# A change to a kernel

A Trainium2 kernel in raw Bass. Each change is traced through the code before it is run; then its result is given, and at the end why.

## The inputs

The reference program's inputs, by name, type and shape:

~~~text
x: float32 [8, 256, 128]
ctx_1024: float32 [8, 64, 128]
mask_SxS2_if1: int32 [256, 64]
mask_BxS2_bk0: bool [8, 64]
L0_xattn_w_sim: float32 [384]
L0_xattn_b_sim: float32 [1]
L0_xattn_W_qv: float32 [512, 128]
L0_xattn_b_qv: float32 [128]
L0_ffn_gate_w: float32 [128, 8]
L0_ffn_gate_b: float32 [8]
L0_ffn_w1: float32 [8, 128, 512]
L0_ffn_b1: float32 [8, 512]
L0_ffn_w2: float32 [8, 512, 128]
L0_ffn_b2: float32 [8, 128]
L1_xattn_Wq: float32 [128, 128]
L1_xattn_bq: float32 [128]
L1_xattn_Wk: float32 [128, 128]
L1_xattn_bk: float32 [128]
L1_xattn_Wv: float32 [128, 128]
L1_xattn_bv: float32 [128]
L1_xattn_Wo: float32 [128, 128]
L1_xattn_bo: float32 [128]
L1_ffn_bn_gamma: float32 [128]
L1_ffn_bn_beta: float32 [128]
L1_ffn_w_q: float32 [2048, 128]
L1_ffn_keys_p: float32 [8, 32, 2, 128]
L1_ffn_down: float32 [8192, 128]
L1_ffn_up: float32 [8192, 128]
L2_xattn_q_w: float32 [128, 128]
L2_xattn_q_b: float32 [128]
L2_xattn_kv_w: float32 [128, 256]
L2_xattn_kv_b: float32 [256]
L2_xattn_proj_w: float32 [128, 128]
L2_xattn_proj_b: float32 [128]
L2_ffn_router_w0: float32 [128, 32]
L2_ffn_wg0: float32 [32, 128, 64]
L2_ffn_wu0: float32 [32, 128, 64]
L2_ffn_wd0: float32 [32, 64, 128]
L2_ffn_router_w1: float32 [128, 32]
L2_ffn_wg1: float32 [32, 128, 64]
L2_ffn_wu1: float32 [32, 128, 64]
L2_ffn_wd1: float32 [32, 64, 128]
L3_xattn_Wq: float32 [128, 1024]
L3_xattn_bq: float32 [1024]
L3_xattn_Wk: float32 [128, 1024]
L3_xattn_bk: float32 [1024]
L3_xattn_Wv: float32 [128, 1024]
L3_xattn_bv: float32 [1024]
L3_xattn_Wo: float32 [1024, 128]
L3_xattn_bo: float32 [128]
L3_xattn_ln_gamma: float32 [128]
L3_xattn_ln_beta: float32 [128]
L3_ffn_gate_w: float32 [64, 128]
L3_ffn_gate_bias: float32 [64]
L3_ffn_We_gate: float32 [64, 128, 64]
L3_ffn_We_up: float32 [64, 128, 64]
L3_ffn_We_down: float32 [64, 64, 128]
L3_ffn_Ws_gate: float32 [128, 64]
L3_ffn_Ws_up: float32 [128, 64]
L3_ffn_Ws_down: float32 [64, 128]
~~~

## The kernel

This version passes the check below. Parts that the changes do not touch are left out, as marked.

~~~python
from contextlib import ExitStack
import concourse.bass as bass
from concourse import mybir
F32 = mybir.dt.float32
F32R = mybir.dt.float32r
BF16 = mybir.dt.bfloat16
I32 = mybir.dt.int32
U32 = mybir.dt.uint32
U8 = mybir.dt.uint8
ALU = mybir.AluOpType
ACT = mybir.ActivationFunctionType
AX = mybir.AxisListType
P = 128
D = 128
B, S, C = 8, 256, 64
# ... lines 16 to 26 left out
E2, E3, FH = 32, 64, 64
# ... lines 28 to 68 left out
NROWS = _place(ROWS, [("b_qv", D), ("bo1", D), ("bo2", D), ("bo3", D), ("ln_gamma", D), ("ln_beta", D),
                      ("gate_b", E0), ("gate_bias", E3), ("b_sim", 1)])
class Core:
    def __init__(self, nc, ctx, dram):
# ... lines 73 to 91 left out
        self.iota = sb("iota", [P, E2])
        self.before = sb("before", [P, G3 * G3])
        self.gates = sb("gates", [P, 2 * E2 + E3])
# ... lines 95 to 101 left out
        self.PS = ctx.enter_context(nc.psum_tensor("PS", [P, 8, BLK], F32))
        self.PB = self.PS[:].bitcast(BF16)
    def rounded(self, name, region, at, width, partitions=P):
# ... lines 105 to 131 left out
        self.xn_ready = k.sem(f"{name}_xn_ready")
        self.xt_turned = k.sem(f"{name}_xt_turned")
        self.xt_ready = k.sem(f"{name}_xt_ready")
def count_tile(dve, k, src, t, added, n, paced):
    dve.wait_ge(added, n)
    if paced is not None and not isinstance(n, int):
        dve.sem_inc(paced, 1)
    return dve.bn_stats(k.stats[:, t, :], src[:, t, :])
def norm_vector(dve, k, nm, own, loaded=None, between=None):
    st, mom = k.stats, k.mom
    mean2, dif, m2, difsq, var, mean, std, rstd = (mom[:, j, :] for j in range(8))
    if not nm.counted:
        for t in range(NT):
            if loaded and t % TPB == 0:
                dve.wait_ge(loaded[t // TPB], 16)
            own.mark(dve.bn_stats(st[:, t, :], nm.src[:, t, :]))
        own.wait()
    own.mark(dve.tensor_tensor(mean2, st[:, :, 1], st[:, :, 4], ALU.add))
    own.mark(dve.tensor_tensor(dif, st[:, :, 1], st[:, :, 4], ALU.subtract))
    own.settle(dve.tensor_tensor(m2, st[:, :, 2], st[:, :, 5], ALU.add))
    own.mark(dve.tensor_scalar(mean, mean2, 0.5, None, ALU.mult))
    own.settle(dve.scalar_tensor_tensor(difsq, dif, D / 4.0, dif, ALU.mult, ALU.mult))
    dve.tensor_tensor(var, difsq, m2, ALU.add).then_inc(nm.var_ready, 1)
    if between:
        between()
    dve.wait_ge(nm.std_ready, 1)
    own.settle(dve.reciprocal(rstd, std))
    for t in range(NT):
        dve.tensor_scalar(k.XN[:, t, :], nm.src[:, t, :], mean[:, t:t + 1], rstd[:, t:t + 1],
                          ALU.subtract, ALU.mult).then_inc(nm.xn_ready, 1)
def norm_scalar(act, k, nm, first=None, high=None):
    act.wait_ge(nm.var_ready, 1)
    act.activation(k.mom[:, 6, :], k.mom[:, 4, :], ACT.Sqrt, bias=k.eps[:, 0:1],
                   scale=1.0 / D).then_inc(nm.std_ready, 1)
    if nm.turn:
        if first:
            first()
        for b in range(NB):
            act.wait_ge(nm.xt_turned, b + 1)
            act.activation(k.XT[:, bass.ts(b, BLK)], k.PS[:, b, :], ACT.Copy).then_inc(nm.xt_ready, 1)
            if high:
                high(act, b)
class SplitNorm(Norm):
    def __init__(self, k, name, src, region, at, counted=False):
        super().__init__(k, name, src, counted=counted)
        self.XH, self.XL = k.rounded(f"{name}_x_high", region, at, T), k.rounded(f"{name}_x_rest", "XN", 0, T)
        self.xh_ready, self.xl_ready = k.sem(f"{name}_xh_ready"), k.sem(f"{name}_xl_ready")
    def vector(self, dve, own):
        norm_vector(dve, self.k, self, own)
        for b in range(NB):
            dve.wait_ge(self.xh_ready, b + 1)
            dve.tensor_tensor(self.XL[:, bass.ts(b, BLK)], self.k.PS[:, b, :], self.XH[:, bass.ts(b, BLK)],
# ... lines 184 to 190 stand in the diff
        if t % TPB == TPB - 1:
            mm.then_inc(nm.xt_turned, 1)
            if behind and t >= TPB:
                behind(t // TPB - 1)
    if behind:
        behind(NB - 1)
def setup(k):
    nc, dram = k.nc, k.dram
    k.made, k.zeroed = k.lasting_sem("constants_made"), k.lasting_sem("zeroed")
    k.x_loaded = [k.lasting_sem(f"x_loaded{q}") for q in range(NB)]
    k.small_loaded, k.ctx_loaded = k.lasting_sem("small_loaded"), k.lasting_sem("ctx_loaded")
    k.l0x_loaded, k.l0f_loaded = k.lasting_sem("l0x_loaded"), k.lasting_sem("l0f_loaded")
    k.w1_loaded = k.lasting_sem("w1_loaded")
    k.att_loaded, k.keys_loaded = k.lasting_sem("att_loaded"), k.lasting_sem("keys_loaded")
    k.l2f_loaded, k.l3x_loaded = k.lasting_sem("l2f_loaded"), k.lasting_sem("l3x_loaded")
    k.l3f_loaded, k.l3d_loaded = k.lasting_sem("l3f_loaded"), k.lasting_sem("l3d_loaded")
    k.ctxK = k.RB[0:C, 0:B * D].rearrange("p (b d) -> p b d", b=B)
    k.Wqv = k.RB[:, 1024:1536].rearrange("p (c n) -> p c n", c=4)
    k.W1_0 = k.RA[:, 0:4096].rearrange("p (e f) -> p e f", e=E0)
    k.W2_0 = k.RA[:, 4096:8192].rearrange("p (e f n) -> p e f n", e=E0, f=K0)
    k.b2_0 = k.RA[0:E0, 8192:8320]
    k.gw0 = k.RA[:, 8320:8328]
    k.Wa = [k.RC[:, at:at + 512].rearrange("p (m n) -> p m n", m=4) for at in (6784, 7296)]
    k.mask1 = k.RC[:, 7808:7936].bitcast(I32).rearrange("p (j c) -> p j c", j=2)
    k.mask2 = k.RC[:, 7936:8064].bitcast(U8).rearrange("p (b c) -> p b c", b=B)
    k.masks = k.RC[:, 8064:8448].bitcast(BF16)
    k.mask1_add = k.masks[:, 0:2 * C].rearrange("p (j c) -> p j c", j=2)
    k.mask2_add = k.masks[:, 2 * C:(2 + B) * C].rearrange("p (b c) -> p b c", b=B)
    k.masks_made = k.lasting_sem("masks_made")
    with nc.Block() as block:
        @block.sync
        def _(sp):
            xv = dram["x"].rearrange("(t p) d -> p t d", p=P)
            for q in range(NB):
                sp.dma_start(k.X[:, 4 * q:4 * q + 4, :], xv[:, 4 * q:4 * q + 4, :]).then_inc(k.x_loaded[q], 16)
        @block.gpsimd
        def _(pool):
            own = Tally(pool, k.made)
            own.settle(pool.memset(k.identf[:], 0.0))
            own.settle(pool.affine_select(out=k.identf[:], in_=k.identf[:], compare_op=ALU.not_equal, fill=1.0,
                                          base=0, pattern=[[-1, P]], channel_multiplier=1))
def loads(sp, k):
    dram = k.dram
    sp.dma_start(k.ctxT[:], dram["ctxT"]).then_inc(k.ctx_loaded, 16)
    sp.dma_start(k.cols[:], dram["cols"]).then_inc(k.ctx_loaded, 16)
    sp.dma_start(k.rows[:], dram["rows"].broadcast_to([P, NROWS])).then_inc(k.small_loaded, 16)
    sp.dma_start(k.gates[:, 0:2 * E2], dram["router2"]).then_inc(k.small_loaded, 16)
    sp.dma_start(k.gates[:, 2 * E2:], dram["gw3"]).then_inc(k.small_loaded, 16)
    sp.dma_start(k.ctxK, dram["ctxK"]).then_inc(k.l0x_loaded, 16)
    sp.dma_start(k.Wqv, dram["Wqv"]).then_inc(k.l0x_loaded, 16)
    sp.dma_start(k.W1_0, dram["w1_0"]).then_inc(k.w1_loaded, 16)
    sp.dma_start(k.W2_0, dram["w2_0"]).then_inc(k.l0f_loaded, 16)
    sp.dma_start(k.b2_0, dram["b2_0"]).then_inc(k.l0f_loaded, 16)
    sp.dma_start(k.gw0, dram["gw0"]).then_inc(k.l0f_loaded, 16)
# ... lines 245 to 261 left out
def constants(pool, k, own):
    own.settle(pool.iota(k.iota[:], pattern=[[1, E2]], base=0, channel_multiplier=0,
# ... lines 264 to 311 left out
def keep_busy(pe, k, bank, times):
    for _ in range(times):
        pe.matmul(k.PS[:, bank, 0:P], k.identf[:], k.identf[:], start=True, stop=True)
def similarity_attention(k):
    nc, PS, RB = k.nc, k.PS, k.RB
    nm = Norm(k, "l0x", k.X)
# ... lines 318 to 353 left out
    with nc.Block() as block:
# ... lines 355 to 450 left out
        def _(pe):
            keep_busy(pe, k, HC, 16)
            norm_tensor(pe, k, nm)
# ... lines 454 to 461 left out
            keep_busy(pe, k, HC, 10)
# ... lines 463 to 466 left out
            keep_busy(pe, k, HC, 22)
# ... lines 468 to 521 left out
class Later(Split):
    def __init__(self, k, name, first, jobs, needs):
        super().__init__(k, name)
        self.first, self.jobs, self.needs = first, jobs, needs
# ... lines 526 to 528 left out
class Experts:
    GATE, UP, ACC, TURN = 0, 2, 6, 7
    def __init__(self, k, name, passes, func, nm, ring, later=None, parts=False):
        self.k, self.passes, self.func, self.parts = k, passes, func, parts
        self.nm, self.XH, self.XL, self.later = nm, nm.XH, nm.XL, later
# ... lines 534 to 546 left out
        self.out_added = k.sem(f"{name}_out_added")
        self.paced, self.paced_count = k.sem(f"{name}_paced"), k.sem(f"{name}_paced_count")
        self.K = len(passes[0])
        self.gates = 2 if passes[0][0].up is not None else 4
        self.M = [k.RW[:, bass.ts(1 + n, BLK)] for n in range(2)]
        self.OT = k.RW[:, bass.ts(3, BLK)]
        self.lag = 3
        self.even = self.K // 4 * 4
        self.HID, self.HIGH, self.REST = [], [], []
        high = k.rounded(f"{name}_hid_high", "RB", 0, 5 * BLK)
        rest = k.rounded(f"{name}_hid_rest", "RB", 5 * BLK, 5 * BLK)
        for c in range(self.K):
            slot = c % 4 if c < self.even else 4
            self.HID.append(k.RW[:, bass.ts(4 + slot if slot < 4 else 0, BLK)])
            self.HIGH.append(high[:, bass.ts(slot, BLK)])
            self.REST.append(rest[:, bass.ts(slot, BLK)])
        self.no, self.last, n = [], {}, -1
        for c, st in enumerate(passes[0]):
            n += st.spread is not None and st.fresh
            self.no.append(n)
            if st.spread is not None:
                self.last[n] = c
        self.KS = n + 1
    def job(self, j, i, g, c):
        return self.later.jobs(j, i, g, c) if self.later and 0 <= c < self.K else None
    def bank_user(self, j, c):
        if c >= 2 or known(j, 1):
            odd = self.K % 2 and c == 0
            return j * self.K + (0 if odd else c - 1)
        return None
    def gate_user(self, j, c):
        return self.bank_user(j, c) if self.gates == 2 else self.slot_user(j, c)
    def slot_user(self, j, c):
        if 4 <= c < self.even:
            return j * self.K + c - 3
        if known(j, 1):
            return j * self.K - self.K + (self.even - 3 + c if c < 4 else c + 1)
        return None
    def spread_steps(self):
        return [(g, i, c, n) for g, steps in enumerate(self.passes) for i in range(NB)
                for c, n in enumerate(self.no) if steps[c].spread is not None and steps[c].fresh]
    def blocks(self, eng, block):
        if self.parts:
            for g, steps in enumerate(self.passes):
                for i in range(NB):
                    block(g * NB + i, i, g, steps, steps if i else self.passes[max(g - 1, 0)])
            return
        for g, steps in enumerate(self.passes):
            before = self.passes[max(g - 1, 0)]
            block(g * NB, 0, g, steps, before)
            with eng.Fori(1, NB) as i:
                block(i + g * NB, i, g, steps, steps)
# ... lines 599 to 605 stand in the diff
        rows = slice(0, st.rows)
        product3(pe, PS[:, e.ACC, :], st.down, (e.HIGH[c][rows, :], e.REST[c][rows, :]),
                 start=(c == 0 and extra is None), stop=(c == K - 1)).then_inc(e.down_done, 1)
    def turn():
        for r in range(TPB):
            mm = pe.transpose(PS[:, e.TURN, bass.ts(r, P)], e.OT[:, bass.ts(r, P)], k.identf[:])
        mm.then_inc(e.out_turned, 1)
    def block(j, i, g, steps, before):
        first = isinstance(j, int) and j == 0
        if first:
            pe.wait_ge(e.nm.xl_ready, NB)
        if e.later and isinstance(i, int) and i == 0 and g > 0:
            e.later.need(pe, "pass", g)
        x = (e.XH[:, bass.ts(i, BLK)], e.XL[:, bass.ts(i, BLK)])
        for c, st in enumerate(steps):
            wait_user(pe, e.weighted, e.gate_user(j, c))
            if first and e.later:
                e.later.need(pe, "in", c)
            if st.rows < P:
                pe.sem_inc(e.paced, 1)
            product3(pe, PS[0:st.rows, e.GATE + c % e.gates, :], st.gate, x, True, True).then_inc(e.gate_ready, 1)
            if st.up is not None:
                wait_user(pe, e.multiplied, e.bank_user(j, c))
                if st.rows < P:
# ... lines 630 to 641 stand in the diff
                if c == e.lag and first and not e.parts:
                    pe.wait_ge(r.wt_ready, NB)
                if c == e.lag and extra is not None:
                    pe.sem_inc(e.paced, 1)
                    extra(pe, i)
                if first and e.later:
                    e.later.need(pe, "down", c - e.lag)
                down(j, c - e.lag, steps[c - e.lag])
            elif known(j, 1):
                down(j - 1, K - e.lag + c, before[K - e.lag + c])
            if c == e.lag + 1 and known(j, 1):
                turn()
    e.blocks(pe, block)
    last = len(e.passes) * NB - 1
    for c in range(K - e.lag, K):
        down(last, c, e.passes[-1][c])
    pe.wait_ge(e.acc_read, last + 1)
    turn()
def experts_scalar(act, e, r):
    PS, K = e.k.PS, e.K
    def copy_sum(blocks):
        act.wait_ge(e.down_done, blocks * K)
        act.activation(e.OT, PS[:, e.ACC, :], ACT.Copy).then_inc(e.acc_read, 1)
    def round_hidden(j, c, st):
        act.wait_ge(e.weighted, j * K + c + 1)
        wait_user(act, e.down_done, e.slot_user(j, c))
        act.activation(e.HIGH[c][0:st.rows, :], e.HID[c][0:st.rows, :], ACT.Copy).then_inc(e.rounded, 1)
    def block(j, i, g, steps, before):
        for c, st in enumerate(steps):
            if c == e.lag and known(j, 1):
                copy_sum(j)
            act.wait_ge(e.gate_ready, j * K + c + 1)
            gate = PS[0:st.rows, e.GATE + c % e.gates, :]
            act.activation(gate, gate, e.func, bias=st.bias).then_inc(e.acted, 1)
            if isinstance(j, int) and j == 0 and c == 1:
                if e.parts:
                    r.store(act, 0)
                else:
                    route_store(act, e.k, r)
            if e.parts and j + 1 < NB and c == r.STORED:
                r.store(act, j + 1)
            if c >= 1:
                round_hidden(j, c - 1, steps[c - 1])
            elif known(j, 1):
                round_hidden(j - 1, K - 1, before[K - 1])
            job = e.job(j, i, g, c)
            if job:
                e.later.round(act, job[1])
            job = e.job(j, i, g, c - 2)
            if job:
                e.later.finish(act, *job)
    e.blocks(act, block)
    round_hidden(len(e.passes) * NB - 1, K - 1, e.passes[-1][K - 1])
    copy_sum(len(e.passes) * NB)
def experts_vector(dve, e, count=True, late=None):
    k, PS, K = e.k, e.k.PS, e.K
# ... lines 698 to 706 left out
    def block(j, i, g, steps, before):
        for c, st in enumerate(steps):
# ... lines 709 to 726 left out
            dve.tensor_tensor(place(e.HID, c, st), factor, PS[rows, e.GATE + c % e.gates, :],
# ... lines 728 to 738 left out
def experts_sync(sp, e, r, between=None):
# ... lines 740 to 746 left out
    for at, (g, i, c, n) in enumerate(e.spread_steps()):
# ... lines 748 to 754 left out
        first, count = e.passes[g][c].spread
        rows = over(r.kept[first:first + count, bass.ts(i, BLK)], 0, P // count)
# ... lines 757 to 770 left out
class Route:
    LOGITS, TURN = 4, 4
    def __init__(self, k, name, experts, groups):
        self.k, self.E, self.G, self.R = k, experts, groups, NT * groups
        n = NT * groups * experts
        RB = k.RB
# ... lines 777 to 792 left out
def route_logits(pe, k, r, nm, gate, b):
    w = r.G * r.E
    pe.wait_ge(nm.xt_ready, b + 1)
    for t in range(TPB * b, TPB * (b + 1)):
        mm = pe.matmul(r.logits[:, bass.ts(t, w)], k.XT[:, bass.ts(t, P)], gate, start=True, stop=True)
    if b == NB - 1:
        mm.then_inc(r.logits_ready, 1)
# ... lines 800 to 819 left out
        own.settle(dve.tensor_reduce(r.z, r.W, AX.X, ALU.add))
    own.settle(dve.tensor_tensor(r.W, r.W, r.T1, ALU.mult))
    if renormalise:
        own.settle(dve.tensor_reduce(r.z, r.W, AX.X, ALU.add))
    own.settle(dve.reciprocal(r.rz, r.z))
    if not renormalise:
        own.settle(dve.tensor_scalar(r.rz, r.rz, 0.5, None, ALU.mult))
    dve.tensor_tensor(r.W, r.W, over(r.rz, 2, r.E), ALU.mult).then_inc(r.w_ready, 1)
def route_exp(act, r):
    act.wait_ge(r.shifted, 1)
    act.activation(r.W, r.W, ACT.Exp).then_inc(r.exped, 1)
def route_turn(pe, k, r):
    pe.wait_ge(r.w_ready, 1)
    for t in range(NT):
        w = r.W[:, bass.ts(t, r.G), :].rearrange("p r e -> p (r e)")
        mm = pe.transpose(k.PS[0:r.G * r.E, r.TURN + t // TPB, bass.ts(t % TPB, P)], w, k.identf[:])
        if t % TPB == TPB - 1:
            mm.then_inc(r.w_turned, 1)
def route_store(act, k, r):
    for q in range(NB):
        act.wait_ge(r.w_turned, q + 1)
        act.activation(r.WT[:, bass.ts(q, BLK)], k.PS[0:r.G * r.E, r.TURN + q, :], ACT.Copy).then_inc(r.wt_ready, 1)
def gelu_experts(k):
    nm, r = SplitNorm(k, "l0f", k.X, "RB", 8320, counted=True), Route(k, "l0f", E0, 1)
    w1, w2 = k.l0f_weights
    steps = [Step(w1.pair(c * P), None, w2.pair(c * P), bias=k.col("b1_0", c), spread=(c // K0, 1),
                  fresh=(c % K0 == 0))
             for c in range(E0 * K0)]
    ex = Experts(k, "l0f", [steps], ACT.Gelu, nm, ("RD", 0))
    vec = k.sem("l0f_vector")
    def bias2(pe, i):
        pe.matmul(k.PS[:, ex.ACC, :], k.b2_0, r.WT[:, bass.ts(i, BLK)], start=True, stop=False)
    with k.nc.Block() as block:
        @block.sync
        def _(sp):
            experts_sync(sp, ex, r)
        @block.gpsimd
        def _(pool):
            k.clear_last(pool)
            experts_gpsimd(pool, ex)
        @block.vector
        def _(dve):
            own = Tally(dve, vec)
            nm.vector(dve, own)
            route_top2(dve, k, r, own, k.row("gate_b"), renormalise=True)
            experts_vector(dve, ex)
        @block.scalar
        def _(act):
            norm_scalar(act, k, nm, high=nm.high)
            route_exp(act, r)
            act.preload_act_table(ex.func)
            experts_scalar(act, ex, r)
# ... lines 872 to 879 stand in the diff
    s = lambda what: k.sem(f"l{n}x_{what}")
    vec, gps, bv_loaded = s("vector"), s("gpsimd"), s("bv_loaded")
    v_ready, v_biased, v_placed, k_ready, k_placed = s("v_ready"), s("v_biased"), s("v_placed"), s("k_ready"), s("k_placed")
    bk_masked, q_ready, q_stored, biased = s("bk_masked"), s("q_ready"), s("q_stored"), s("biased")
    score_ready, shifted, exped, p_turned, p_stored = s("score_ready"), s("shifted"), s("exped"), s("p_turned"), s("p_stored")
    pv_ready, scaled, out_ready, out_added = s("pv_ready"), s("scaled"), s("out_ready"), s("out_added")
    wq, wk, wv, wo = (wa[:, m, :] for m in range(4))
    Kh = RB[:, 0:4096].rearrange("p (b h c) -> p b h c", b=B, h=H // 2)
    Kf = RB[:, 0:4096].rearrange("p (b m) -> p b m", b=B)
    V = RB[:, 4096:6144].rearrange("p (b t u e) -> p b t u e", b=B, t=4, u=2)
    QT = RB[:, 6144:8192]
    SS = [RB[:, 8192 + HC * r:8192 + HC * (r + 1)] for r in range(4)]
    PT = [RB[:, 12288 + HC * r:12288 + HC * (r + 1)] for r in range(2)]
    rec = [RB[:, 14336 + P * r:14336 + P * (r + 1)] for r in range(2)]
    oT = [RB[:, 14592 + P * r:14592 + P * (r + 1)] for r in range(2)]
    Vb = RB[:, 14848:15872].rearrange("p (b t e) -> p b t e", b=B, t=4)
    bv = k.RW[:, 0:D]
    top = [k.RW[:, 128 + H * r:128 + H * (r + 1)] for r in range(2)]
    masked_bk = k.RW[:, 160:160 + H // 2]
    TURN, PV, OUT, KB = 4, 6, 7, 7
    score = [PS[:, 2 * r:2 * r + 2, :].rearrange("p a f -> p (a f)") for r in range(2)]
    turn_ps = PS[:, TURN:TURN + 2, :].rearrange("p a f -> p (a f)")
    v_ps = turn_ps.rearrange("p (b t e) -> p b t e", b=B, t=4)
    heads = lambda a: a.rearrange("p (h c) -> p h c", c=C)
    scale = (D // H) ** -0.5
    with nc.Block() as block:
        @block.sync
        def _(sp):
            sp.dma_start(bv, k.dram[f"bv{n}"].broadcast_to([P, D])).then_inc(bv_loaded, 16)
            if before:
                before(sp)
        @block.vector
        def _(dve):
            own = Tally(dve, vec)
            dve.tensor_scalar(masked_bk, k.head8[:], k.col(f"bk{n}"), None, ALU.mult).then_inc(bk_masked, 1)
            norm_vector(dve, k, nm, own)
            dve.wait_ge(bv_loaded, 16)
            dve.wait_ge(v_ready, B)
            for h in range(2):
                half = slice(h * B // 2, (h + 1) * B // 2)
                dve.tensor_tensor(Vb[:, half].rearrange("p b t e -> p b (t e)"),
                                  v_ps[:, half].rearrange("p b t e -> p b (t e)"), over(bv, 1, B // 2),
                                  ALU.add).then_inc(v_biased, 1)
            dve.wait_ge(nm.xn_ready, NT)
            dve.tensor_tensor(k.X[:], k.X[:], over(k.row(f"bo{n}"), 1, NT), ALU.add).then_inc(biased, 1)
            def normalise(t):
                dve.wait_ge(pv_ready, t + 1)
                own.settle(dve.reciprocal(rec[t % 2], PS[:, PV, P:2 * P]))
                if t >= 2:
                    dve.wait_ge(out_ready, t - 1)
                dve.tensor_tensor(oT[t % 2], rec[t % 2], PS[:, PV, 0:P], ALU.mult).then_inc(scaled, 1)
            def add_out(t):
# ... lines 932 to 973 left out
            store_x(0)
            for q in range(1, NB):
                store_x(q)
                store_q(q - 1)
            store_q(NB - 1)
            def exp(t):
                act.wait_ge(shifted, t + 1)
                act.activation(SS[t % 4], SS[t % 4], ACT.Exp, scale=scale).then_inc(exped, 1)
            exp(0)
            exp(1)
            if ahead:
                act.wait_ge(ahead.loaded, ahead.count)
                for t in range(2):
                    ahead.round(act, ahead.span(0, t))
            for t in range(NT):
                act.wait_ge(p_turned, t + 1)
                if t >= 2:
                    act.wait_ge(pv_ready, t - 1)
                act.activation(PT[t % 2], turn_ps, ACT.Copy).then_inc(p_stored, 1)
                if t + 2 < NT:
                    exp(t + 2)
                if ahead:
                    if t + 2 < NT:
                        ahead.round(act, ahead.span((t + 2) // 4, (t + 2) % 4))
                    ahead.finish(act, t, ahead.span(t // 4, t % 4))
        @block.gpsimd
        def _(pool):
            k.clear_last(pool)
            pool.wait_ge(nm.xn_ready, NT)
            for h in range(2):
                half = slice(h * B // 2, (h + 1) * B // 2)
                pool.wait_ge(v_biased, h + 1)
                for u in range(2):
                    m = over(over(k.vmask[:, u, :], 1, 4), 1, B // 2)
                    pool.tensor_tensor(V[:, half, :, u, :], Vb[:, half], m, ALU.mult).then_inc(v_placed, 1)
            if ahead:
                for t in range(NT):
                    ahead.subtract(pool, t, ahead.span(t // 4, t % 4))
        @block.tensor
        def _(pe):
            pe.wait_ge(k.att_loaded, 64)
            pe.wait_ge(k.masks_made, 2)
            pe.matmul(PS[:, KB, :], wk, k.ctxT[:], start=True, stop=True).then_inc(k_ready, 1)
            for b in range(B):
                for h in range(2):
                    mm = pe.matmul(v_ps[C * h:C * h + C, b].rearrange("p t e -> p (t e)"), k.ctxT[:, bass.ts(b, C)], wv,
                                   start=True, stop=True)
                mm.then_inc(v_ready, 1)
            def make_q(q):
                pe.wait_ge(nm.xt_ready, q + 1)
                if q == 1:
                    pe.wait_ge(k_placed, H // 2)
                if q >= 2:
# ... lines 1027 to 1033 stand in the diff
                if t >= 2:
                    pe.wait_ge(shifted, t - 1)
                for h in range(2):
                    rows = slice(64 * h, 64 * h + 64)
                    pe.matmul(score[t % 2][:, bass.ts(h, BLK)], QT[rows, bass.ts(t, P)], Kf[rows, b, :], start=True,
                              stop=False)
                for h in range(2):
                    m = mask[:, t % 2, :] if per_tile else mask[:, b, :]
                    mm = pe.matmul(heads(score[t % 2][:, bass.ts(h, BLK)]), k.identb[:], over(m, 1, H // 2),
                                   start=False, stop=True)
                mm.then_inc(score_ready, 1)
            def turn(t):
                pe.wait_ge(exped, t + 1)
                if t >= 1:
                    pe.wait_ge(p_stored, t)
                for c in range(8):
                    mm = pe.transpose(turn_ps[:, bass.ts(c, P)], SS[t % 4][:, bass.ts(c, P)], k.identf[:])
                mm.then_inc(p_turned, 1)
            def values(t):
                pe.wait_ge(p_stored, t + 1)
                if t >= 1:
                    pe.wait_ge(scaled, t)
                b = t // 2
                for u in range(2):
                    for q in range(4):
                        pe.matmul(PS[32 * q:32 * q + 32, PV, 0:P], V[:, b, q, u, :], PT[t % 2][:, bass.ts(2 * q + u, P)],
                                  start=(u == 0), stop=(u == 1))
                for u in range(2):
                    for q in range(4):
                        mm = pe.matmul(PS[32 * q:32 * q + 32, PV, P:2 * P], k.vmask[:, u, :],
                                       PT[t % 2][:, bass.ts(2 * q + u, P)], start=(u == 0), stop=(u == 1))
                mm.then_inc(pv_ready, 1)
            def output(t):
                pe.wait_ge(scaled, t + 1)
                if t >= 1:
                    pe.wait_ge(out_added, t)
                pe.matmul(PS[:, OUT, 0:D], oT[t % 2], wo, start=True, stop=True).then_inc(out_ready, 1)
            for q in range(NB):
                pe.wait_ge(nm.xt_ready, q + 1)
            pe.wait_ge(k_placed, H // 2)
            scores(0)
            scores(1)
            pe.wait_ge(v_placed, 4)
            pe.wait_ge(q_stored, NB)
            for t in range(NT):
                if t + 2 < NT:
                    scores(t + 2)
                turn(t)
                if t >= 1:
                    values(t - 1)
                if t >= 2:
                    output(t - 2)
            values(NT - 1)
# ... lines 1087 to 1090 left out
def product_keys(k):
    nc, PS, RA, RB, RC = k.nc, k.PS, k.RA, k.RB, k.RC
    nm = Norm(k, "l1f", k.X, counted=True)
# ... lines 1094 to 1122 left out
    with nc.Block() as block:
# ... lines 1124 to 1238 left out
        def _(pe):
# ... lines 1240 to 1243 left out
            norm_tensor(pe, k, nm)
# ... lines 1245 to 1297 left out
def attention_2(k):
# ... lines 1299 to 1304 left out
    n = 3 * E2 * FH
# ... lines 1306 to 1309 left out
class BlockRoute(Route):
# ... lines 1311 to 1313 left out
    def __init__(self, k, name):
        super().__init__(k, name, E2, 2)
        self.n = TPB * self.G
        rows = lambda a: a.rearrange("p (r e) -> p r e", e=self.E)
        self.W, self.L = rows(k.XT[:, 0:NT * 2 * E2]), rows(k.XT[:, NT * 2 * E2:2 * NT * 2 * E2])
# ... lines 1319 to 1368 left out
                       ACT.Copy).then_inc(self.wt_ready, 1)
    def keep(self, sp, q):
        sp.wait_ge(self.wt_ready, q + 1)
        sp.dma_start(self.kept[:, bass.ts(q, BLK)], self.WT[:, bass.ts(q, BLK)]).then_inc(self.kept_ready[q], 16)
def silu_experts(k):
    nm, r = SplitNorm(k, "l2f", k.X, "RB", 8320, counted=True), BlockRoute(k, "l2f")
    n = E2 * FH
    quarter = 3 * n // 4
    second = Pieces(k, "l2f_second", "RA", 3 * n, [(quarter, region, at) for region, at in (
        ("RB", 10368), ("RB", 10368 + quarter), ("RB", 10368 + 2 * quarter), ("RC", 3 * n))])
    job_steps = [1, 5, 9, 13]
    def jobs(j, i, g, c):
        if g == 0 and known(i, 1) and c in job_steps:
            m = job_steps.index(c)
            return (i - 1) * 4 + m, tuple(a[:, bass.ts(i - 1, quarter // 3)] for a in second.pieces[m])
        return None
    later = Later(k, "l2f_later", [], jobs, {("pass", 1): 12})
    passes = []
    for g, w in enumerate((k.l2f_first, second)):
        passes.append([Step(*(w.pair(m * n + c * P) for m in range(3)), spread=(E2 * g + 2 * c, 2))
                       for c in range(PAIRS)])
    ex = Experts(k, "l2f", passes, ACT.Silu, nm, ("RD", 0), later, parts=True)
    vec = k.sem("l2f_vector")
    with k.nc.Block() as block:
        @block.sync
        def _(sp):
            def load(j):
                if j == NB:
                    sp.wait_ge(ex.acc_read, NB)
                    for n, m in enumerate("qkvo"):
                        sp.dma_start(k.RA[:, bass.ts(n, 1024)], k.dram[f"w{m}3"]).then_inc(k.l3x_loaded, 16)
            sp.wait_ge(k.l2f_loaded, 96)
            experts_sync(sp, ex, r, between=load)
        @block.gpsimd
        def _(pool):
            k.clear_last(pool)
            experts_gpsimd(pool, ex)
        @block.vector
        def _(dve):
            own = Tally(dve, vec)
            nm.vector(dve, own)
            r.shift(dve, own)
            for piece in range(r.PIECES):
                r.vector(dve, own, 0, piece)
            def late(j, c):
                if j + 1 < NB and r.STARTS <= c < r.STARTS + r.PIECES:
                    r.vector(dve, own, j + 1, c - r.STARTS)
            experts_vector(dve, ex, late=late)
        @block.scalar
        def _(act):
            norm_scalar(act, k, nm, high=nm.high)
            r.scalar(act)
            act.preload_act_table(ex.func)
# ... lines 1422 to 1429 stand in the diff
    def vector(self, dve, own, out_added):
        k = self.k
        dve.wait_ge(out_added, NT)
        norm_vector(dve, k, self.nm, own)
        dve.wait_ge(self.nm.xn_ready, NT)
        own.settle(dve.tensor_tensor(k.XN[:], k.XN[:], over(k.row("ln_gamma"), 1, NT), ALU.mult))
        dve.wait_ge(self.shifted, 1)
        dve.tensor_tensor(k.X[:], k.X[:], k.XN[:], ALU.add)
    def scalar(self, act):
        norm_scalar(act, self.k, self.nm)
    def gpsimd(self, pool):
        k = self.k
        pool.tensor_tensor(k.X[:], k.X[:], over(k.row("ln_beta"), 1, NT), ALU.add).then_inc(self.shifted, 1)
def attention_3(k):
    nc, PS, RA, RB, RW = k.nc, k.PS, k.RA, k.RB, k.RW
    nm, post = Norm(k, "l3x", k.X, counted=True), PostNorm(k)
    s = lambda what: k.sem(f"l3x_{what}")
    vec, biased = s("vector"), s("biased")
    folded, rest_made = s("query_weights_folded"), s("rest_made")
    k_ready, k_stored = s("k_ready"), s("k_stored")
    m_ready, m_stored = s("m_ready"), (s("m_stored_scalar"), s("m_stored_vector"))
    v_ready, v_stored, vw_ready, vw_stored = s("v_ready"), s("v_stored"), s("vw_ready"), s("vw_stored")
    score_ready, shifted = s("score_ready"), s("shifted")
    exped, summed, normed, p_turned, p_stored = s("exped"), s("summed"), s("normed"), s("p_turned"), s("p_stored")
    out_ready, out_added = s("out_ready"), s("out_added")
    wq, wk, wv, wo = (RA[:, bass.ts(n, 1024)].rearrange("p (c m) -> p c m", c=8) for n in range(4))
    KT = RB[:, 0:4096].rearrange("p (c n) -> p c n", c=8)
    VT = RB[:, 4096:8192].rearrange("p (c n) -> p c n", c=8)
    VW = RB[:, 8192:16384].rearrange("p (b j d) -> p b j d", b=B, d=D)
    VW_unit = RB[:, 8192:16384].rearrange("p (b h i f) -> p b i h f", b=B, h=2, i=2)
    MK = [RA[:, 4096:8192].rearrange("p (c n) -> p c n", c=8), KT]
    SS = [RA[:, 1024:2048], RA[:, 0:1024], RW[:, 0:HC], RW[:, HC:2 * HC]]
    PT = [RW[:, 2 * HC:3 * HC], RA[:, 2048:3072]]
    top, tot, rec = ([RW[:, at + H * r:at + H * (r + 1)] for r in range(4)] for at in (3584, 3648, 3712))
    rest = RW[:, 3776:3777]
    TURN, OUT = 4, 6
    pair = lambda n: PS[:, n:n + 2, :].rearrange("p a f -> p (a f)")
    score, turn_ps = [pair(0), pair(2)], pair(TURN)
    vw_ps, out_ps = PS[:, TURN:TURN + 2, 0:2 * D], [PS[:, OUT + r, 0:D] for r in range(2)]
    heads = lambda a: a.rearrange("p (h c) -> p h c", c=C)
    k.l3f_first = Pieces(k, "l3f_first", "RC", 0, [(3584, "RA", 8192), (3584, "RD", 0)])
    ahead = Ahead(k, "l3f_first", [k.l3f_first.cut(at, 1792) for at in range(0, 7168, 1792)], 448, k.l3f_loaded, 80)
    with nc.Block() as block:
        @block.sync
        def _(sp):
            sp.wait_ge(k.keys_loaded, 64)
            sp.wait_ge(k.att_loaded, 64)
            sp.dma_start(k.RC[:, 0:4096], k.dram["wg3"]).then_inc(k.l3f_loaded, 16)
            sp.dma_start(k.RC[:, 4096:8192], k.dram["wu3"]).then_inc(k.l3f_loaded, 16)
            sp.dma_start(k.RC[:, 8192:8256], k.dram["wgs3"]).then_inc(k.l3f_loaded, 16)
            sp.dma_start(k.RC[:, 8256:8320], k.dram["wus3"]).then_inc(k.l3f_loaded, 16)
            sp.dma_start(k.RC[0:FH, 8320:8448], k.dram["wds3"]).then_inc(k.l3f_loaded, 16)
            sp.wait_ge(out_added, NT)
# ... lines 1483 to 1591 left out
        def _(pe):
# ... lines 1593 to 1613 left out
            norm_tensor(pe, k, nm)
# ... lines 1615 to 1674 left out
class GroupedRoute(Route):
# ... lines 1676 to 1678 left out
    def __init__(self, k, name):
        super().__init__(k, name, E2, 2)
        self.W, self.L = k.XT[:, 0:NT * E3], k.XT[:, NT * E3:2 * NT * E3]
# ... lines 1682 to 1684 left out
    def vector(self, dve, own, q, piece):
        k, r = self.k, self
        nt, t0, t1 = TPB, TPB * q, TPB * (q + 1)
        L, W, T1, T2 = r.L[:, t0 * E3:t1 * E3], r.W[:, t0 * E3:t1 * E3], r.T1, r.T2
        tokens = lambda a: a.rearrange("p (t e) -> p t e", e=E3)
# ... lines 1690 to 1750 left out
        elif piece == 22:
            dve.tensor_tensor(tokens(W), tokens(W), over(rz, 2, E3), ALU.mult).then_inc(r.w_ready, 1)
    def turn(self, pe, q):
# ... lines 1754 to 1756 left out
        for t in range(TPB):
            mm = pe.transpose(self.k.PS[0:E3, self.BANK[q], bass.ts(t, P)],
                              self.W[:, bass.ts(TPB * q + t, E3)], self.k.identf[:])
        mm.then_inc(self.w_turned, 1)
    def store(self, act, q):
        act.wait_ge(self.w_turned, q + 1)
        act.activation(self.WT[:, bass.ts(q, BLK)], self.k.PS[0:E3, self.BANK[q], :],
# ... lines 1764 to 1767 left out
def grouped_experts(k):
    nm, r = SplitNorm(k, "l3f", k.X, "RA", 5376), GroupedRoute(k, "l3f")
    n = E3 * FH
# ... lines 1771 to 1775 left out
    steps = [Step(pair(c * P), pair(n + c * P), down.pair(c * P), spread=(2 * c, 2)) for c in range(2 * PAIRS)]
    steps.append(Step(own_in.pair(0, FH), own_in.pair(FH, FH), own_down.pair(0)))
    at_step = {1: down.cut(1024, 512), 4: down.cut(1536, 512), 7: down.cut(2048, 512), 10: down.cut(2560, 512),
               13: tail.cut(0, 512), 16: down.cut(3072, 512), 19: tail.cut(512, 512), 22: down.cut(3584, 512),
               25: own_in.cut(0, 2 * FH), 28: own_down.cut(0, D)}
    number = {c: m + 1 for m, c in enumerate(at_step)}
    needs = {("down", 0): 1, ("down", 8): 2, ("down", 12): 3, ("down", 16): 4, ("down", 20): 5, ("in", 24): 6,
             ("down", 24): 7, ("in", 28): 8, ("down", 28): 9, ("in", 32): 11}
    def jobs(j, i, g, c):
        return (number[c], at_step[c]) if isinstance(j, int) and j == 0 and c in at_step else None
    later = Later(k, "l3f_later", [down.cut(0, 1024)], jobs, needs)
    out_stored = k.lasting_sem("out_stored")
    ex = Experts(k, "l3f", [steps], ACT.Silu, nm, ("RB", 9856), later, parts=True)
    vec = k.sem("l3f_vector")
    with k.nc.Block() as block:
        @block.sync
        def _(sp):
            ov = k.out.rearrange("b (j p) d -> p (b j) d", p=P)
            def store(q):
                sp.wait_ge(ex.out_added, q + 1)
                tiles = slice(TPB * q, TPB * (q + 1))
                sp.dma_start(ov[:, tiles, :], k.X[:, tiles, :]).then_inc(out_stored, 16)
            def store_last(j):
                if j >= 1:
                    store(j - 1)
            experts_sync(sp, ex, r, between=store_last)
            store(NB - 1)
            sp.wait_ge(out_stored, 16 * NB)
        @block.gpsimd
        def _(pool):
            k.clear_last(pool)
            later.subtract(pool, 0, later.first[0])
            experts_gpsimd(pool, ex)
        @block.vector
        def _(dve):
            own = Tally(dve, vec)
            nm.vector(dve, own)
            for piece in range(r.PIECES):
                r.vector(dve, own, 0, piece)
            def late(i, c):
                if i + 1 < NB and r.STARTS <= c < r.STARTS + r.PIECES:
                    r.vector(dve, own, i + 1, c - r.STARTS)
            experts_vector(dve, ex, count=False, late=late)
        @block.scalar
        def _(act):
            act.wait_ge(k.l3d_loaded, 16)
            later.round(act, later.first[0])
            norm_scalar(act, k, nm, high=nm.high)
            act.wait_ge(r.logits_ready, 1)
            act.activation(r.W, r.logits, ACT.Sigmoid).then_inc(r.exped, 1)
            later.finish(act, 0, later.first[0])
            act.preload_act_table(ex.func)
# ... lines 1828 to 1835 stand in the diff
    with ExitStack() as ctx:
        k = Core(nc, ctx, dram)
        setup(k)
        k.out = out
        for layer in LAYERS:
            layer(k)
def layouts(v):
    import numpy as np
    a = {}
    c = lambda z: np.ascontiguousarray(z)
    pairs = lambda w: c(w.reshape(-1, 2, D, FH).transpose(2, 0, 3, 1).reshape(D, -1))
    pairs_down = lambda w: c(w.reshape(-1, 2, FH, D).transpose(2, 1, 0, 3).reshape(P, -1))
    ctx = v["ctx_1024"]
    a["x"] = c(v["x"].reshape(T, D))
    a["ctxT"] = c(ctx.reshape(B * C, D).T)
    a["ctxK"] = c(ctx.transpose(1, 0, 2))
    a["Wqv"] = c(v["L0_xattn_W_qv"].reshape(4, D, D).transpose(1, 0, 2))
    a["w1_0"] = c(v["L0_ffn_w1"].transpose(1, 0, 2))
    a["w2_0"] = c(v["L0_ffn_w2"].reshape(E0, K0, P, D).transpose(2, 0, 1, 3))
    a["b2_0"] = c(v["L0_ffn_b2"])
    a["gw0"] = c(v["L0_ffn_gate_w"])
    a["wa1"] = c(np.stack([v[f"L1_xattn_W{m}"].T for m in "qkvo"], axis=1))
    kv = v["L2_xattn_kv_w"]
    a["wa2"] = c(np.stack([v["L2_xattn_q_w"], kv[:, :D], kv[:, D:], v["L2_xattn_proj_w"]], axis=1))
    a["bv1"] = c(v["L1_xattn_bv"].reshape(1, D))
    a["bv2"] = c(v["L2_xattn_kv_b"][D:].reshape(1, D))
    a["mask1"] = c(v["mask_SxS2_if1"].reshape(2, P, C).transpose(1, 0, 2))
    a["mask2"] = c(v["mask_BxS2_bk0"].reshape(1, B * C)).view(np.int32)
    a["w_q"] = c(v["L1_ffn_w_q"].reshape(2 * NH, P, D).transpose(1, 0, 2).reshape(P, 2 * NH * D))
    a["keysT"] = c(v["L1_ffn_keys_p"].transpose(3, 2, 0, 1).reshape(P, 2 * NH * NK))
    a["downT"] = c(v["L1_ffn_down"][:NE].T)
    a["up"] = c(v["L1_ffn_up"][:NE].reshape(NE // P, P, D).transpose(1, 0, 2).reshape(P, NE // P * D))
    for g in range(2):
        a[f"wg2_{g}"] = pairs(v[f"L2_ffn_wg{g}"])
        a[f"wu2_{g}"] = pairs(v[f"L2_ffn_wu{g}"])
        a[f"wd2_{g}"] = pairs_down(v[f"L2_ffn_wd{g}"])
    a["router2"] = c(np.concatenate([v["L2_ffn_router_w0"], v["L2_ffn_router_w1"]], axis=1))
    a["wq3"] = c(v["L3_xattn_Wq"].reshape(D, 8, P).transpose(2, 1, 0).reshape(P, 8 * D))
    for m in "kv":
        a[f"w{m}3"] = c(v[f"L3_xattn_W{m}"])
    a["wo3"] = c(v["L3_xattn_Wo"].reshape(8, P, D).transpose(1, 0, 2).reshape(P, 8 * D))
    a["wg3"] = pairs(v["L3_ffn_We_gate"])
    a["wu3"] = pairs(v["L3_ffn_We_up"])
    a["wd3"] = pairs_down(v["L3_ffn_We_down"])
    a["gw3"] = c(v["L3_ffn_gate_w"].T)
    a["wgs3"] = c(v["L3_ffn_Ws_gate"])
    a["wus3"] = c(v["L3_ffn_Ws_up"])
    a["wds3"] = c(v["L3_ffn_Ws_down"])
    col = lambda z: z.reshape(-1, P).T
    kb = v["L2_xattn_kv_b"]
    a["cols"] = c(np.concatenate([col(z) for z in (
        v["L0_xattn_w_sim"], v["L0_ffn_b1"].reshape(-1), v["L1_xattn_bq"], v["L1_xattn_bk"],
# ... lines 1888 to 1907 left out
~~~

## The check

Each version is built for the chip and then run in the instruction-level simulator with its race detector on. The run must end, and the outputs must be finite and agree with the reference within bounds. A version can fail by a data race, a semaphore race, a deadlock, NaN or inf, wrong values, a read of memory that it has not written, or a refusal by the build. The simulator fills memory that was never written with NaN and refuses most reads of bytes that still belong to an earlier tile. The race detector takes semaphore waits and drains, with what follows from them, as order. Queue order serves between TensorE's matmuls and transposes, except in the row-tile case below; on another engine it does not order a compute instruction's write after an earlier compute instruction's read, whatever the distance. It also counts as data races, when nothing orders them, two engines on one PSUM bank and 32-partition quadrant, reads included; two matmuls from different row tiles of one tiling mode into one bank and quadrant; and two Pool instructions in which different Q7 cores both read or both write the same 16 partitions, the cores being counted from each operand's start partition. A wait on an engine's compute instruction covers its earlier compute instructions. Most reads of SBUF or PSUM bytes last written under another tensor's name are refused, padding included.

## Change 1, to the kernel above

~~~diff
--- before.py
+++ after.py
@@ -184,7 +184,8 @@
                               ALU.subtract).then_inc(self.xl_ready, 1)
     def high(self, act, b):
         act.activation(self.XH[:, bass.ts(b, BLK)], self.k.PS[:, b, :], ACT.Copy).then_inc(self.xh_ready, 1)
-def norm_tensor(pe, k, nm, behind=None):
+def norm_tensor(pe, k, nm, behind=None, spare=0):
+    keep_busy(pe, k, 6, spare)
     for t in range(NT):
         pe.wait_ge(nm.xn_ready, t + 1)
         mm = pe.transpose(k.PS[:, t // TPB, bass.ts(t % TPB, P)], k.XN[:, t, :], k.identf[:])
@@ -599,7 +600,7 @@
 def wait_user(eng, sem, count):
     if count is not None:
         eng.wait_ge(sem, count)
-def experts_tensor(pe, e, r, extra=None):
+def experts_tensor(pe, e, r, extra=None, spare=(0, 0)):
     k, K, PS = e.k, e.K, e.k.PS
     def down(j, c, st):
         pe.wait_ge(e.hidden_ready, j * K + c + 1)
@@ -630,12 +631,15 @@
                     pe.sem_inc(e.paced, 1)
                 product3(pe, PS[0:st.rows, e.UP + c % 2, :], st.up, x, True, True).then_inc(e.up_ready, 1)
             if first and c == 1:
+                keep_busy(pe, k, e.ACC, spare[0])
                 if e.parts:
                     r.turn(pe, 0)
                 else:
                     route_turn(pe, k, r)
             if e.parts and j + 1 < NB and c == r.TURNED:
                 r.turn(pe, j + 1)
+            if first and c == 1:
+                keep_busy(pe, k, e.ACC, spare[1])
             if c >= e.lag:
                 if c == e.lag and known(j, 1):
                     pe.wait_ge(e.acc_read, j)
@@ -872,8 +876,8 @@
         @block.tensor
         def _(pe):
             pe.wait_ge(k.l0f_loaded, 48)
-            norm_tensor(pe, k, nm, behind=lambda b: route_logits(pe, k, r, nm, k.gw0, b))
-            experts_tensor(pe, ex, r, extra=bias2)
+            norm_tensor(pe, k, nm, behind=lambda b: route_logits(pe, k, r, nm, k.gw0, b), spare=16)
+            experts_tensor(pe, ex, r, extra=bias2, spare=(6, 8))
 def narrow_attention(k, n, wa, mask, per_tile, before=None, ahead=None):
     nc, PS, RB = k.nc, k.PS, k.RB
     nm = Norm(k, f"l{n}x", k.X, counted=(n == 1))
@@ -1027,7 +1031,7 @@
                     pe.wait_ge(q_stored, q - 1)
                 pe.matmul(PS[:, PV + q % 2, :], wq, k.XT[:, bass.ts(q, BLK)], start=True,
                           stop=True).then_inc(q_ready, 1)
-            norm_tensor(pe, k, nm, behind=make_q)
+            norm_tensor(pe, k, nm, behind=make_q, spare=12 if n == 1 else 18)
             def scores(t):
                 b = t // 2
                 pe.wait_ge(q_stored, t // TPB + 1)
@@ -1422,8 +1426,8 @@
             experts_scalar(act, ex, r)
         @block.tensor
         def _(pe):
-            norm_tensor(pe, k, nm, behind=lambda b: route_logits(pe, k, r, nm, k.gates[:, 0:2 * E2], b))
-            experts_tensor(pe, ex, r)
+            norm_tensor(pe, k, nm, behind=lambda b: route_logits(pe, k, r, nm, k.gates[:, 0:2 * E2], b), spare=8)
+            experts_tensor(pe, ex, r, spare=(16, 28))
 class PostNorm:
     def __init__(self, k):
         self.k, self.nm, self.shifted = k, Norm(k, "l3y", k.XN, turn=False, counted=True), k.sem("l3y_shifted")
@@ -1828,8 +1832,8 @@
             experts_scalar(act, ex, r)
         @block.tensor
         def _(pe):
-            norm_tensor(pe, k, nm, behind=lambda b: route_logits(pe, k, r, nm, k.gates[:, 2 * E2:2 * E2 + E3], b))
-            experts_tensor(pe, ex, r)
+            norm_tensor(pe, k, nm, behind=lambda b: route_logits(pe, k, r, nm, k.gates[:, 2 * E2:2 * E2 + E3], b), spare=66)
+            experts_tensor(pe, ex, r, spare=(28, 28))
 LAYERS = [similarity_attention, gelu_experts, attention_1, product_keys, attention_2, silu_experts,
           attention_3, grouped_experts]
 def program(nc, dram, out):
~~~

### Trace

1. The hunks in order.
 - `norm_tensor` gains `spare` and first calls `keep_busy(pe, k, 6, spare)`. Each repetition writes `PS[:, 6, 0:128]`, 128 partitions of bank 6, from `identf`.
 - `experts_tensor` gains `spare=(0, 0)`.
 - Inside its block, at `first and c == 1`, `keep_busy(pe, k, e.ACC, spare[0])` precedes the router turn and `keep_busy(pe, k, e.ACC, spare[1])` follows it. `ACC` is 6.
 - `gelu_experts` passes 16 and (6, 8).
 - `narrow_attention` passes 12 or 18.
 - `silu_experts` passes 8 and (16, 28).
 - `grouped_experts` passes 66 and (28, 28).
 No semaphore, shape or SBUF buffer is altered.

2. Legality of the new matmuls. The operands are `k.identf[:]` twice and the output is 128 fp32 columns, 512 bytes, inside one 2 KiB bank. The same helper already runs in `similarity_attention`, and `identf` is the identity operand of every `pe.transpose` printed. The new instructions carry no `then_inc`, so no semaphore count shifts. Each one has `start=True`, which clears the written-bits of bank 6 in all four quadrants. The operand form is legal; what remains is who else uses bank 6.

3. `norm_tensor` callers with the default. `similarity_attention`, `product_keys` and `attention_3` call `norm_tensor(pe, k, nm)`, so `spare` is 0 and `range(0)` emits nothing. Those three are unchanged.

4. `norm_tensor` in `gelu_experts`, `spare=16`. Is anything on bank 6 at that point?
 - The transposes go to `PS[:, t // TPB, ...]`. With T = 8 x 256 = 2048 there are 16 tiles, four per bank, so banks 0 to 3.
 - `norm_scalar` and `SplitNorm` read banks `b` = 0 to 3.
 - `route_logits` writes `r.logits`, whose printed base is `LOGITS = 4`; 16 x 8 = 128 columns fit one bank.
 - Within the block, bank 6 is next written by `route_turn`, later on the same TensorE queue. The Trainium skill's tensor engine page states that matmuls start and complete in program order, so writer against writer is ordered.
 The sixteen early matmuls close.

5. `norm_tensor` in `narrow_attention`, 12 or 18. Before it TensorE writes bank `KB` = 7 and `v_ps`, banks 4 and 5. Bank 6 is `PV`, first used by `make_q(0)` as `PS[:, PV + q % 2, :]`, which is called from `behind` after the first transposes. Its readers start after `q_ready`, and that increment comes later in the same in-order queue than the spare matmuls. A reader of `PV` therefore cannot meet them.

6. `spare[0]` in `gelu_experts`. At j = 0, c = 1 TensorE issues the gate product to bank `0 + 1 % 4` = 1, then six matmuls to bank 6, then `route_turn`. Could another engine be on bank 6 already? ScalarE's `route_store` reads banks 4 to 7, but only after `act.wait_ge(r.w_turned, q + 1)`. `w_turned` is raised by transposes issued after these six, and TensorE completes in order. The accumulator bank gets its first real group only in `bias2` and `down`, at c = 3. These six close.

7. `spare[1]` in `gelu_experts`. The route there is a plain `Route`, whose class line is `LOGITS, TURN = 4, 4`. `route_turn` writes `k.PS[0:r.G * r.E, r.TURN + t // TPB, bass.ts(t % TPB, P)]`:
 - t = 0 to 3 goes to bank 4, and t = 3 raises `w_turned` to 1;
 - t = 4 to 7 goes to bank 5, to 2;
 - t = 8 to 11 goes to bank 6, and t = 11 raises it to 3;
 - t = 12 to 15 goes to bank 7, to 4.
 With `G` = 1 and `E` = 8 the rows are 0 to 7, quadrant 0. Directly after t = 15, `keep_busy(pe, k, e.ACC, 8)` writes `PS[:, 6, 0:128]` eight times, quadrant 0 included.

8. Who reads bank 6 then, and is the write held behind that read? ScalarE at j = 0, c = 1 takes the branch `route_store(act, e.k, r)`, since `parts` is false. For q = 2 it waits `w_turned` >= 3 and copies `k.PS[0:8, 4 + 2, :]`, all 512 columns, into `WT`, then raises `wt_ready`. For TensorE the last wait before the spare matmuls is `pe.wait_ge(r.w_ready, 1)` in `route_turn`. It shows only that VectorE finished the weights, before any transpose was read. The waits between gate product and turn do not help either: `gate_user(0, 1)` is `slot_user(0, 1)`, which returns `None` for c below 4 in the first block, and `st.up` is `None`.

9. Does a later line close it? The first wait that orders TensorE behind the four copies is `if c == e.lag and first and not e.parts: pe.wait_ge(r.wt_ready, NB)`. `lag` is 3, so it is issued two steps later, at c = 3. In the old code every write to bank 6 after the turn came behind that wait. The eight new matmuls sit at c = 1, ahead of it. ScalarE's read and TensorE's writes of bank 6, quadrant 0, are unordered.

10. Timing and content. After t = 11 only four transposes separate TensorE from the spare writes, while ScalarE must still finish the copies of banks 4 and 5 before bank 6. An overwrite before the read is likely, which would put identity columns where the weights of tokens 1024 to 1151 belong: finite wrong values as a further effect. The Trainium skill's PSUM page adds that two engines on one bank and quadrant at once raise a collision, disjoint columns or not. The race does not depend on which side wins.

11. The remaining callers, briefly. In `silu_experts` and `grouped_experts` the early matmuls on bank 6 precede uses on the same queue. For `spare[0]` and `spare[1]`, the turn of route 0 goes to `self.BANK[q]`, whose value is in lines left out, so nothing is claimed. These layers run after `gelu_experts` anyway.

12. Weighing. One fault is found: in `gelu_experts` the eight `spare[1]` matmuls write bank 6 while `route_store` reads it with no wait in between. It is present on every schedule and lies in the second layer, ahead of any comparison of outputs. The instructions are legal and no semaphore count changed, so neither a build refusal nor a hang is expected. Wrong values would follow only behind the race. The forecast is a data race on PSUM bank 6.

Verdict before the run: it fails with a data race (chance of passing: 3 in 100).

### Result

The version failed with a data race.

~~~text
PsumBankConflict: PSUM bank conflict (core 0): Activation READ(PS) and the earlier PE WRITE(PS) both use PSUM bank 6, partitions 0-31, and nothing orders them: the earlier instruction is PE instruction #272 and engine Activation is only synchronized with PE instructions through #260.
Prior Instruction I-2006 :  PE Matmult out=[dt.float32@PS_set+3072:[[4096, 128], [1, 128]]] in=[dt.float32@identf_set:[[128, 128], [1, 128]], dt.float32@identf_set:[[128, 128], [1, 128]]] start_tensor_calc=True stop_tensor_calc=True tile_size=(128, 128) tile_position=(0, 0) 
Current Instruction I-1492 : ACT Activation wait:S[l0f_w_turned]>=3 out=[dt.float32@RB_set+7296:[[16384, 8], [1, 512]]] in=[dt.float32@PS_set+3072:[[4096, 8], [1, 512]], 0, 1, 0] func=ActivationFunctionType.Copy  update:S[l0f_wt_ready]++1
~~~

## Trying a fix

Steps 7 to 9 found this: PE #272 is a `spare[1]` matmul on bank 6, and Activation waiting `l0f_w_turned` >= 3 is `route_store` at q = 2, synchronized only through PE #260. The repair needs a bank that no turn is using.

~~~diff
--- before.py
+++ after.py
@@ -640,5 +640,6 @@
                 r.turn(pe, j + 1)
             if first and c == 1:
-                keep_busy(pe, k, e.ACC, spare[1])
+                idle = e.GATE + 2 if not e.parts else e.TURN if r.BANK[0] == e.ACC else e.ACC
+                keep_busy(pe, k, idle, spare[1])
             if c >= e.lag:
                 if c == e.lag and known(j, 1):
~~~

Bank 2 in `gelu_experts` has been released by the `xl_ready` wait, and its next product, c = 2, follows on TensorE with `start=True`. In the two layers with `parts`, the bank of turn 0 stands in left-out lines, so the test avoids it: bank 6 stays unless that turn uses it, else bank 7. Counts and buffers are unchanged. The remaining risk is a left-out user of bank 6 or 7, or a later fault the first one hid. Chance of passing: 86 in 100.

The patched version passed the check.

The run confirms that `gelu_experts` passes with its eight matmuls on bank 2; the patched version was not run on a chip. The patch cures the race, adds no wait and keeps every filler matmul. Another bank was not the only possible repair, as the try says it was: a wait for `wt_ready` ahead of the filler would also order it behind the reads. The `r.BANK[0]` test goes beyond the reported fault: it guards against a value in left-out lines. The run shows neither which bank it picks nor that it was needed, and no run tried bank 7 by itself.

## Why change 1 failed

The deciding rule is that two engines may not touch one PSUM bank and quadrant without order, reads included; the check's text, the message and the Trainium skill's PSUM page give it. Before the change, `pe.wait_ge(r.wt_ready, NB)` stood ahead of each write to bank 6 after the turn, those of `bias2` and `down`. The six `spare[0]` matmuls need no such wait, since the reader waits on transposes that follow them on an in-order queue.

A chip could be harmed: that page reports a collision error and wrong reads, and a completed overwrite puts an identity where tile 8's weights belong. Not run on a chip.

The trace in hindsight. The forecast was right. Steps 7 to 9 decided it, and their conclusion holds.

Step 8 is false in placing the `gate_user` wait between the gate product and the turn: `wait_user(pe, e.weighted, e.gate_user(j, c))` stands before the product. Its conclusion holds, since that call waits for nothing for `c` below 4 in the first block.

Step 4 is false in "Within the block, bank 6 is next written by `route_turn`": the six `spare[0]` matmuls write bank 6 just before `route_turn`. Its conclusion holds, since they share the in-order queue. Step 11 left `self.BANK[q]` open, lines left out. The patched version keeps the counts `spare=(16, 28)` and `spare=(28, 28)` and passes, but it picks the bank of the second count by a test on `r.BANK[0]`, so its run does not settle whether bank 6 is free there. Step 10's likely overwrite fits the message, which calls the PE write the earlier one; the failing run stopped at the race, so wrong values were not shown.

To carry over. When filler matmuls are put on a PSUM bank that looks idle, check every access to that bank by another engine in the quadrants that the filler writes. Each must be ordered on one side: either TensorE has waited, directly or through a chain of waits and drains, until that access was done, or the other engine waits, directly or through such a chain, until the filler is done, for instance for an increment by the filler or by a TensorE matmul, transpose or drain after it. A wait for the data that the turn consumed does not cover the reads of what the turn wrote.
